# Raw-engine pipeline for the embedding gather, two interaction layers and top tower, with hand-placed semaphores

A Trainium2 kernel in raw Bass, reviewed for correctness before it was run.

## The reference

~~~python
import numpy as np
import jax
import jax.numpy as jnp
def _softmax(x, axis=-1):
    return jax.nn.softmax(x, axis=axis)
def _gelu(x):
    return jax.nn.gelu(x, approximate=True)
def _silu(x):
    return jax.nn.silu(x)
def _sigmoid(x):
    return jax.nn.sigmoid(x)
def _layernorm(x, axis=-1, eps=1e-05):
    m = jnp.mean(x, axis=axis, keepdims=True)
    v = jnp.var(x, axis=axis, keepdims=True)
    return (x - m) / jnp.sqrt(v + eps)
def _scatter_add(tgt, idx, src, axis=0):
    return tgt.at[idx].add(src)
def _segment_sum(src, seg, n):
    return jax.ops.segment_sum(src, seg, n)
kernel_name = 'mk_dlrm_tower_d1_rec_r8_3ad142'
def setup_inputs(seed: int=0):
    np.random.seed(seed)
    _w = jnp.asarray
    def _rec_inputs():
        import jax
        import jax.numpy as jnp
        _tk = jax.random.key(seed)
        dense_ctx = jax.random.normal(jax.random.fold_in(_tk, 190), (512, 16), jnp.float32)
        ids = jnp.stack([jax.random.randint(jax.random.fold_in(_tk, 200 + f), (512,), 0, v, jnp.int32) for f, v in enumerate([12500, 1250, 1250, 1250, 12500, 1000, 12500, 12500, 1000, 1000, 125000, 12500, 1250, 1250, 1250, 1000, 1250, 12500, 12500, 1000, 1250, 12500, 1250, 1000, 12500, 125000, 125000, 125000, 1000, 1250, 1250, 12500, 1000, 12500, 1000, 125000, 1000, 125000, 12500])], axis=1)
        tbl_0 = 0.05 * jax.random.normal(jax.random.fold_in(_tk, 500 + 0), (12500, 16), jnp.float32)
        tbl_1 = 0.05 * jax.random.normal(jax.random.fold_in(_tk, 500 + 1), (1250, 16), jnp.float32)
        tbl_2 = 0.05 * jax.random.normal(jax.random.fold_in(_tk, 500 + 2), (1250, 16), jnp.float32)
        tbl_3 = 0.05 * jax.random.normal(jax.random.fold_in(_tk, 500 + 3), (1250, 16), jnp.float32)
        tbl_4 = 0.05 * jax.random.normal(jax.random.fold_in(_tk, 500 + 4), (12500, 16), jnp.float32)
        tbl_5 = 0.05 * jax.random.normal(jax.random.fold_in(_tk, 500 + 5), (1000, 16), jnp.float32)
        tbl_6 = 0.05 * jax.random.normal(jax.random.fold_in(_tk, 500 + 6), (12500, 16), jnp.float32)
        tbl_7 = 0.05 * jax.random.normal(jax.random.fold_in(_tk, 500 + 7), (12500, 16), jnp.float32)
        tbl_8 = 0.05 * jax.random.normal(jax.random.fold_in(_tk, 500 + 8), (1000, 16), jnp.float32)
        tbl_9 = 0.05 * jax.random.normal(jax.random.fold_in(_tk, 500 + 9), (1000, 16), jnp.float32)
        tbl_10 = 0.05 * jax.random.normal(jax.random.fold_in(_tk, 500 + 10), (125000, 16), jnp.float32)
        tbl_11 = 0.05 * jax.random.normal(jax.random.fold_in(_tk, 500 + 11), (12500, 16), jnp.float32)
        tbl_12 = 0.05 * jax.random.normal(jax.random.fold_in(_tk, 500 + 12), (1250, 16), jnp.float32)
        tbl_13 = 0.05 * jax.random.normal(jax.random.fold_in(_tk, 500 + 13), (1250, 16), jnp.float32)
        tbl_14 = 0.05 * jax.random.normal(jax.random.fold_in(_tk, 500 + 14), (1250, 16), jnp.float32)
        tbl_15 = 0.05 * jax.random.normal(jax.random.fold_in(_tk, 500 + 15), (1000, 16), jnp.float32)
        tbl_16 = 0.05 * jax.random.normal(jax.random.fold_in(_tk, 500 + 16), (1250, 16), jnp.float32)
        tbl_17 = 0.05 * jax.random.normal(jax.random.fold_in(_tk, 500 + 17), (12500, 16), jnp.float32)
        tbl_18 = 0.05 * jax.random.normal(jax.random.fold_in(_tk, 500 + 18), (12500, 16), jnp.float32)
        tbl_19 = 0.05 * jax.random.normal(jax.random.fold_in(_tk, 500 + 19), (1000, 16), jnp.float32)
        tbl_20 = 0.05 * jax.random.normal(jax.random.fold_in(_tk, 500 + 20), (1250, 16), jnp.float32)
        tbl_21 = 0.05 * jax.random.normal(jax.random.fold_in(_tk, 500 + 21), (12500, 16), jnp.float32)
        tbl_22 = 0.05 * jax.random.normal(jax.random.fold_in(_tk, 500 + 22), (1250, 16), jnp.float32)
        tbl_23 = 0.05 * jax.random.normal(jax.random.fold_in(_tk, 500 + 23), (1000, 16), jnp.float32)
        tbl_24 = 0.05 * jax.random.normal(jax.random.fold_in(_tk, 500 + 24), (12500, 16), jnp.float32)
        tbl_25 = 0.05 * jax.random.normal(jax.random.fold_in(_tk, 500 + 25), (125000, 16), jnp.float32)
        tbl_26 = 0.05 * jax.random.normal(jax.random.fold_in(_tk, 500 + 26), (125000, 16), jnp.float32)
        tbl_27 = 0.05 * jax.random.normal(jax.random.fold_in(_tk, 500 + 27), (125000, 16), jnp.float32)
        tbl_28 = 0.05 * jax.random.normal(jax.random.fold_in(_tk, 500 + 28), (1000, 16), jnp.float32)
        tbl_29 = 0.05 * jax.random.normal(jax.random.fold_in(_tk, 500 + 29), (1250, 16), jnp.float32)
        tbl_30 = 0.05 * jax.random.normal(jax.random.fold_in(_tk, 500 + 30), (1250, 16), jnp.float32)
        tbl_31 = 0.05 * jax.random.normal(jax.random.fold_in(_tk, 500 + 31), (12500, 16), jnp.float32)
        tbl_32 = 0.05 * jax.random.normal(jax.random.fold_in(_tk, 500 + 32), (1000, 16), jnp.float32)
        tbl_33 = 0.05 * jax.random.normal(jax.random.fold_in(_tk, 500 + 33), (12500, 16), jnp.float32)
        tbl_34 = 0.05 * jax.random.normal(jax.random.fold_in(_tk, 500 + 34), (1000, 16), jnp.float32)
        tbl_35 = 0.05 * jax.random.normal(jax.random.fold_in(_tk, 500 + 35), (125000, 16), jnp.float32)
        tbl_36 = 0.05 * jax.random.normal(jax.random.fold_in(_tk, 500 + 36), (1000, 16), jnp.float32)
        tbl_37 = 0.05 * jax.random.normal(jax.random.fold_in(_tk, 500 + 37), (125000, 16), jnp.float32)
        tbl_38 = 0.05 * jax.random.normal(jax.random.fold_in(_tk, 500 + 38), (12500, 16), jnp.float32)
        _rk = jax.random.fold_in(_tk, 7)
        W_top1 = 0.0606339 * jax.random.normal(jax.random.fold_in(_tk, 801), (272, 512), jnp.float32)
        W_top2 = 0.0441942 * jax.random.normal(jax.random.fold_in(_tk, 802), (512, 256), jnp.float32)
        W_top3 = 0.0625 * jax.random.normal(jax.random.fold_in(_tk, 803), (256, 1), jnp.float32)
        b_top1 = jnp.zeros((512,), jnp.float32)
        b_top2 = jnp.zeros((256,), jnp.float32)
        return (dense_ctx, ids, tbl_0, tbl_1, tbl_2, tbl_3, tbl_4, tbl_5, tbl_6, tbl_7, tbl_8, tbl_9, tbl_10, tbl_11, tbl_12, tbl_13, tbl_14, tbl_15, tbl_16, tbl_17, tbl_18, tbl_19, tbl_20, tbl_21, tbl_22, tbl_23, tbl_24, tbl_25, tbl_26, tbl_27, tbl_28, tbl_29, tbl_30, tbl_31, tbl_32, tbl_33, tbl_34, tbl_35, tbl_36, tbl_37, tbl_38, W_top1, b_top1, W_top2, b_top2, W_top3)
    dense_ctx, ids, tbl_0, tbl_1, tbl_2, tbl_3, tbl_4, tbl_5, tbl_6, tbl_7, tbl_8, tbl_9, tbl_10, tbl_11, tbl_12, tbl_13, tbl_14, tbl_15, tbl_16, tbl_17, tbl_18, tbl_19, tbl_20, tbl_21, tbl_22, tbl_23, tbl_24, tbl_25, tbl_26, tbl_27, tbl_28, tbl_29, tbl_30, tbl_31, tbl_32, tbl_33, tbl_34, tbl_35, tbl_36, tbl_37, tbl_38, W_top1, b_top1, W_top2, b_top2, W_top3 = _rec_inputs()
    def _L0_rec_setup():
        import jax, jax.numpy as jnp
        import numpy as np
        B, F0, D = (256, 39, 16)
        H1, H2 = (128, 128)
        key = jax.random.key(seed)
        k1, k2, k3 = jax.random.split(key, 3)
        x = jax.random.normal(k1, (B, F0, D), dtype=jnp.float32)
        def xavier(k, out_c, in_c):
            bound = np.sqrt(6.0 / (in_c + out_c)).astype(np.float32)
            return jax.random.uniform(k, (out_c, in_c, 1), dtype=jnp.float32, minval=-bound, maxval=bound)
        W0 = xavier(k2, H1, F0 * F0)
        W1 = xavier(k3, H2, F0 * H1)
        return {'input': x, 'W0': W0, 'W1': W1}
    _L0_rec_all = _L0_rec_setup()
    _L0_rec_in = {k: v for k, v in _L0_rec_all.items() if k in ('W0', 'W1')}
    del _L0_rec_all
    return {'dense_ctx': dense_ctx, 'ids': ids, 'tbl_0': tbl_0, 'tbl_1': tbl_1, 'tbl_2': tbl_2, 'tbl_3': tbl_3, 'tbl_4': tbl_4, 'tbl_5': tbl_5, 'tbl_6': tbl_6, 'tbl_7': tbl_7, 'tbl_8': tbl_8, 'tbl_9': tbl_9, 'tbl_10': tbl_10, 'tbl_11': tbl_11, 'tbl_12': tbl_12, 'tbl_13': tbl_13, 'tbl_14': tbl_14, 'tbl_15': tbl_15, 'tbl_16': tbl_16, 'tbl_17': tbl_17, 'tbl_18': tbl_18, 'tbl_19': tbl_19, 'tbl_20': tbl_20, 'tbl_21': tbl_21, 'tbl_22': tbl_22, 'tbl_23': tbl_23, 'tbl_24': tbl_24, 'tbl_25': tbl_25, 'tbl_26': tbl_26, 'tbl_27': tbl_27, 'tbl_28': tbl_28, 'tbl_29': tbl_29, 'tbl_30': tbl_30, 'tbl_31': tbl_31, 'tbl_32': tbl_32, 'tbl_33': tbl_33, 'tbl_34': tbl_34, 'tbl_35': tbl_35, 'tbl_36': tbl_36, 'tbl_37': tbl_37, 'tbl_38': tbl_38, 'W_top1': W_top1, 'b_top1': b_top1, 'W_top2': W_top2, 'b_top2': b_top2, 'W_top3': W_top3, 'L0_rec_W0': _L0_rec_in['W0'], 'L0_rec_W1': _L0_rec_in['W1']}
def reference(dense_ctx, ids, tbl_0, tbl_1, tbl_2, tbl_3, tbl_4, tbl_5, tbl_6, tbl_7, tbl_8, tbl_9, tbl_10, tbl_11, tbl_12, tbl_13, tbl_14, tbl_15, tbl_16, tbl_17, tbl_18, tbl_19, tbl_20, tbl_21, tbl_22, tbl_23, tbl_24, tbl_25, tbl_26, tbl_27, tbl_28, tbl_29, tbl_30, tbl_31, tbl_32, tbl_33, tbl_34, tbl_35, tbl_36, tbl_37, tbl_38, W_top1, b_top1, W_top2, b_top2, W_top3, L0_rec_W0, L0_rec_W1):
    import jax
    import jax.numpy as jnp
    def _L0_rec_ref(input, W0, W1):
        import jax, jax.numpy as jnp
        import numpy as np
        B, F0, D = (256, 39, 16)
        H1, H2 = (128, 128)
        x0 = input
        h = input
        outs = []
        for W in (W0, W1):
            Hout, P, _ = W.shape
            Hk = h.shape[1]
            Wr = W[:, :, 0].reshape(Hout, x0.shape[1], Hk)
            h = jnp.einsum('bfd,bqd,hfq->bhd', x0, h, Wr)
            outs.append(h)
        result = jnp.concatenate(outs, axis=1)
        return jnp.sum(result, axis=2)
    e = jnp.stack([tbl_0[ids[:, 0]], tbl_1[ids[:, 1]], tbl_2[ids[:, 2]], tbl_3[ids[:, 3]], tbl_4[ids[:, 4]], tbl_5[ids[:, 5]], tbl_6[ids[:, 6]], tbl_7[ids[:, 7]], tbl_8[ids[:, 8]], tbl_9[ids[:, 9]], tbl_10[ids[:, 10]], tbl_11[ids[:, 11]], tbl_12[ids[:, 12]], tbl_13[ids[:, 13]], tbl_14[ids[:, 14]], tbl_15[ids[:, 15]], tbl_16[ids[:, 16]], tbl_17[ids[:, 17]], tbl_18[ids[:, 18]], tbl_19[ids[:, 19]], tbl_20[ids[:, 20]], tbl_21[ids[:, 21]], tbl_22[ids[:, 22]], tbl_23[ids[:, 23]], tbl_24[ids[:, 24]], tbl_25[ids[:, 25]], tbl_26[ids[:, 26]], tbl_27[ids[:, 27]], tbl_28[ids[:, 28]], tbl_29[ids[:, 29]], tbl_30[ids[:, 30]], tbl_31[ids[:, 31]], tbl_32[ids[:, 32]], tbl_33[ids[:, 33]], tbl_34[ids[:, 34]], tbl_35[ids[:, 35]], tbl_36[ids[:, 36]], tbl_37[ids[:, 37]], tbl_38[ids[:, 38]]], axis=1)
    z = _L0_rec_ref(e, L0_rec_W0, L0_rec_W1)
    z = z.reshape(z.shape[0], -1)
    h = jnp.concatenate([z, dense_ctx], axis=1)
    h = jnp.maximum(h @ W_top1 + b_top1, 0.0)
    h = jnp.maximum(h @ W_top2 + b_top2, 0.0)
    y = h @ W_top3
    return y
_drawn_inputs = setup_inputs
def setup_inputs(seed=0):
    import zlib
    import numpy as np
    out = dict(_drawn_inputs(seed))
    spreads = {'b_top1': (0.0, 0.1), 'b_top2': (0.0, 0.1)}
    factors = {'tbl_0': 6.811,
     'tbl_1': 6.339,
     'tbl_2': 6.936,
     'tbl_3': 6.997,
     'tbl_4': 7.158,
     'tbl_5': 7.419,
     'tbl_6': 7.14,
     'tbl_7': 6.802,
     'tbl_8': 7.506,
     'tbl_9': 7.294,
     'tbl_10': 7.485,
     'tbl_11': 6.758,
     'tbl_12': 7.351,
     'tbl_13': 7.32,
     'tbl_14': 7.467,
     'tbl_15': 6.84,
     'tbl_16': 6.471,
     'tbl_17': 7.84,
     'tbl_18': 7.454,
     'tbl_19': 7.258,
     'tbl_20': 6.94,
     'tbl_21': 7.46,
     'tbl_22': 7.398,
     'tbl_23': 7.227,
     'tbl_24': 6.363,
     'tbl_25': 7.055,
     'tbl_26': 7.067,
     'tbl_27': 6.992,
     'tbl_28': 7.308,
     'tbl_29': 7.238,
     'tbl_30': 6.669,
     'tbl_31': 6.927,
     'tbl_32': 7.16,
     'tbl_33': 6.827,
     'tbl_34': 7.499,
     'tbl_35': 7.608,
     'tbl_36': 7.305,
     'tbl_37': 6.441,
     'tbl_38': 6.579,
     'L0_rec_W1': 8.0}
    for name, (base, spread) in spreads.items():
        noise = np.random.default_rng([zlib.crc32(name.encode()), seed]).standard_normal(out[name].shape)
        drawn = base * np.exp(spread * noise) if base else spread * noise
        out[name] = jnp.asarray(drawn.astype(out[name].dtype))
    for name, factor in factors.items():
        out[name] = (out[name] * factor).astype(out[name].dtype)
    return out
~~~

## The kernel

A first version; none has passed the check yet.

The kernel computes the whole recommendation tower for 512 samples in four batch tiles, using the symmetry of the first interaction layer to cut its field pairs to twenty cyclic differences packed into seven tiles. First-layer products are split into high and low fp32r parts so that three fast matmuls stand in for a full fp32 one. The second layer is summed over the embedding dimension through per-sample Gram matrices. Its work and the MLP of one tile are spread over slots beside the first layer of the next tile, with every engine ordered by explicit semaphores.

~~~python
from contextlib import ExitStack
import numpy as np
import concourse.bass as bass
from concourse import mybir
F32 = mybir.dt.float32
F32R = mybir.dt.float32r
I32 = mybir.dt.int32
U32 = mybir.dt.uint32
ALU = mybir.AluOpType
ACT = mybir.ActivationFunctionType
P = 128
BATCH = 512
FIELDS = 39
DIM = 16
HID = 128
DENSE = 16
TOP1 = 512
TOP2 = 256
BTILES = BATCH // P
BLOCKS = 3
ROWS = BLOCKS * FIELDS
FANS = 2
PLAIN = tuple(-FANS * BLOCKS * a % FIELDS for a in range(4))
STACKS = FANS + len(PLAIN)
TILES = ((0, 0, 3), (1, 0, 3), (0, 1, 3), (1, 1, 3), (0, 2, 3), (1, 2, 3), (0, 3, 2))
NT = len(TILES)
def covered_differences():
    out = []
    for fan, plain, blocks in TILES:
        for j in range(blocks):
            gap = (fan * BLOCKS + j - PLAIN[plain]) % FIELDS
            out.append(min(gap, FIELDS - gap))
    return sorted(out)
assert covered_differences() == list(range(FIELDS // 2 + 1))
CHUNK_D = 4
CHUNKS = DIM // CHUNK_D
COLS = CHUNK_D * P
STEPS = BTILES * CHUNKS
SLOTS = CHUNKS * NT
GROUP = P // DIM
GROUPS = P // GROUP
XF = FIELDS + 1
PAIRS = (NT + 1) // 2
P_RING = 2
SPLIT_RING = 5
XT_SLOT = (0, 1)
H_SLOT = (2, 8, 12, 16)
G_SLOT = 5
Z2_SLOT = 21
Z2_PARTS = ((0, 8), (8, 16), (16, 24), (24, 32), (32, FIELDS))
MLP1_SLOT = Z2_SLOT + len(Z2_PARTS)
MLP2_SLOT = MLP1_SLOT + 1
assert MLP2_SLOT < SLOTS
WT_BANKS = (FIELDS + 3) // 4
def build(nc, ids, tables, dense, w0, w1, wt1, b1, wt2, b2, wt3, out):
    with ExitStack() as ctx:
        def sb(name, shape, dt=F32):
            return ctx.enter_context(nc.sbuf_tensor(name, shape, dt))
        def bank(name):
            return ctx.enter_context(nc.psum_tensor(name, [P, 512], F32))
        def sem(name):
            return ctx.enter_context(nc.semaphore(name))
        idx = sb("idx", [P, BTILES, FIELDS], I32)
        x_rows = sb("x_rows", [P, 2, FIELDS * DIM])
        x_wide = sb("x_wide", [P, (4 + FANS * BLOCKS) * FIELDS * DIM])
        ident = sb("ident", [P, P])
        stacks = sb("stacks", [P, 2 * P * DIM + 2 * COLS])
        pairs = sb("pairs", [P, P_RING, 2, COLS])
        pairs_hi = sb("pairs_hi", [P, SPLIT_RING, 2, COLS], F32R)
        pairs_lo = sb("pairs_lo", [P, SPLIT_RING, 2, COLS], F32R)
        w0_hi = sb("w0_hi", [P, NT, P], F32R)
        w0_lo = sb("w0_lo", [P, NT, P], F32R)
        w1_t = sb("w1_t", [P, FIELDS, P])
        h1 = sb("h1", [P, 2, P * DIM])
        h1_rows = sb("h1_rows", [P, 2, 4, P])
        x_cols = sb("x_cols", [P, GROUPS, XF])
        x_diag = sb("x_diag", [P, GROUPS, GROUP * XF])
        gram = sb("gram", [P, XF, P])
        z2_sb = sb("z2_sb", [P, P])
        dense_sb = sb("dense_sb", [P, BTILES, DENSE])
        dense_t = sb("dense_t", [DENSE, BATCH])
        wt1_z = sb("wt1_z", [P, 2, TOP1])
        wt1_d = sb("wt1_d", [DENSE, TOP1])
        wt2_sb = sb("wt2_sb", [P, TOP1 // P, TOP2])
        wt3_sb = sb("wt3_sb", [P, TOP2 // P])
        b1_sb = sb("b1_sb", [P, TOP1 // P])
        b2_sb = sb("b2_sb", [P, TOP2 // P])
        hid1 = sb("hid1", [P, TOP1 // P, P])
        hid2 = sb("hid2", [P, TOP2 // P, P])
        y_sb = sb("y_sb", [1, BATCH])
        x_rep = x_wide[:, 0:4 * FIELDS * DIM].rearrange("p (f d) -> p f d", d=DIM)
        x_fan = x_wide[:, 4 * FIELDS * DIM:].rearrange("p (f d) -> p f d", d=DIM)
        def fan0_tile(tile):
            return stacks[:, (tile % 2) * P * DIM:(tile % 2 + 1) * P * DIM]
        def fan_chunk(fan, s, rows):
            if fan == 0:
                c = s % CHUNKS
                by_d = fan0_tile(s // CHUNKS)[0:rows].rearrange("p (b d) -> p d b", d=DIM)
                return by_d[:, c * CHUNK_D:(c + 1) * CHUNK_D, :]
            at = 2 * P * DIM + (s % 2) * COLS
            return stacks[0:rows, at:at + COLS].rearrange("p (d b) -> p d b", b=P)
        wsym = x_wide[:, 0:4 * FIELDS * FIELDS].rearrange("p (f q) -> p f q", q=2 * FIELDS)
        w0_raw = stacks[:, 0:FIELDS * FIELDS].rearrange("p (f q) -> p f q", q=FIELDS)
        w0_tiles = stacks[:, 2048:2048 + NT * ROWS].rearrange("p (n r) -> p n r", r=ROWS)
        w1_raw = gram[:].rearrange("p f q -> p (f q)")[:, 0:FIELDS * HID].rearrange(
            "p (f q) -> p f q", q=HID)
        T = [bank("stack_bank0"), bank("stack_bank1")]
        L = [bank("layer1_bank0"), bank("layer1_bank1")]
        H = bank("h1_rows_bank")
        G = [bank("gram_bank0"), bank("gram_bank1")]
        M = bank("tower_bank")
        ids_in = sem("ids_in")
        w0_in = sem("w0_in")
        w1_in = sem("w1_in")
        small_in = sem("small_in")
        x_landed = [sem(f"x_landed{t}") for t in range(BTILES)]
        ident_zero = sem("ident_zero")
        ident_done = sem("ident_done")
        sym_done = sem("sym_done")
        w0_tiled = sem("w0_tiled")
        consts_done = sem("consts_done")
        w0_turned = sem("w0_turned")
        w0_hi_done = sem("w0_hi_done")
        w0_lo_done = sem("w0_lo_done")
        w1_turned = sem("w1_turned")
        w1_kept_act = sem("w1_kept_act")
        w1_kept_dve = sem("w1_kept_dve")
        dense_turned = sem("dense_turned")
        dense_kept = sem("dense_kept")
        x_rep_done = sem("x_rep_done")
        x_fan_done = sem("x_fan_done")
        stack_turned = sem("stack_turned")
        stack_kept = sem("stack_kept")
        pairs_done = sem("pairs_done")
        hi_done = sem("hi_done")
        lo_done = sem("lo_done")
        tile_used = sem("tile_used")
        layer1_done = sem("layer1_done")
        h1_kept = sem("h1_kept")
        xcols_turned = sem("xcols_turned")
        xcols_kept = sem("xcols_kept")
        xdiag_in = [sem("xdiag_in0"), sem("xdiag_in1")]
        rows_turned = sem("rows_turned")
        rows_kept = sem("rows_kept")
        gram_done = sem("gram_done")
        gram_kept = sem("gram_kept")
        z2_done = sem("z2_done")
        z2_kept = sem("z2_kept")
        top1_done = sem("top1_done")
        top1_kept = sem("top1_kept")
        top2_done = sem("top2_done")
        top2_kept = sem("top2_kept")
        y_done = sem("y_done")
        y_kept = sem("y_kept")
        y_out = sem("y_out")
        SMALL_LOADS = 7
        def w1_bank(n):
            return (L + G)[n % 4]
        def w1_count(n):
            return min(4, FIELDS - 4 * n)
        def kept_before(n, parity):
            return (n - parity) // 2 + 1
        def pair_slot(s, pair):
            return (s * PAIRS + pair) % SPLIT_RING
        block = ctx.enter_context(nc.Block())
        @block.sync
        def _(sp):
            sp.dma_start(idx[:], ids).then_inc(ids_in, 16)
            sp.dma_start(w0_raw, w0).then_inc(w0_in, 16)
            sp.dma_start(w1_raw, w1).then_inc(w1_in, 16)
            sp.dma_start(dense_sb[:], dense.rearrange("(t p) c -> p t c", p=P)).then_inc(small_in, 16)
            sp.dma_start(wt1_z[:], wt1[0:2 * HID, :].rearrange("(k p) n -> p k n", p=P)).then_inc(small_in, 16)
            sp.dma_start(wt1_d[:], wt1[2 * HID:2 * HID + DENSE, :]).then_inc(small_in, 16)
            sp.dma_start(wt2_sb[:], wt2.rearrange("(k p) n -> p k n", p=P)).then_inc(small_in, 16)
            sp.dma_start(wt3_sb[:], wt3).then_inc(small_in, 16)
            sp.dma_start(b1_sb[:], b1).then_inc(small_in, 16)
            sp.dma_start(b2_sb[:], b2).then_inc(small_in, 16)
            for u in range(BTILES):
                for half in range(2):
                    g0, g1 = half * GROUPS // 2, (half + 1) * GROUPS // 2
                    sp.wait_ge(xcols_kept, 2 * u + half + 1)
                    if u:
                        sp.wait_ge(gram_done, (u - 1) * GROUPS + g1)
                    else:
                        sp.wait_ge(consts_done, 2)
                    for b in range(GROUP):
                        rows = slice(b * DIM, (b + 1) * DIM)
                        sp.dma_start(x_diag[rows, g0:g1, b * XF:(b + 1) * XF],
                                     x_cols[rows, g0:g1, :]).then_inc(xdiag_in[half], 16)
            sp.wait_ge(y_kept, BTILES)
            sp.dma_start(out, y_sb[:]).then_inc(y_out, 16)
            sp.wait_ge(y_out, 16)
        @block.gpsimd
        def _(pool):
            nc.gpsimd.memset(ident[:], 0.0).then_inc(ident_zero, 1)
            pool.wait_ge(ident_zero, 1)
            nc.gpsimd.affine_select(out=ident[:], in_=ident[:], compare_op=ALU.not_equal, fill=1.0,
                                    base=0, pattern=[[-1, P]], channel_multiplier=1).then_inc(ident_done, 1)
            pool.wait_ge(ids_in, 16)
            for t in range(BTILES):
                if t >= 2:
                    pool.wait_ge(x_rep_done, t - 1)
                for f in range(FIELDS):
                    nc.gpsimd.indirect_dma_start(
                        out=x_rows[:, t % 2, f * DIM:(f + 1) * DIM], out_offset=None, in_=tables[f],
                        in_offset=bass.IndirectOffsetOnAxis(ap=idx[:, t, f:f + 1].bitcast(U32), axis=0),
                    ).then_inc(x_landed[t], 16)
        @block.scalar
        def _(act):
            act.wait_ge(w0_turned, 2)
            nc.scalar.activation(w0_hi[0:ROWS, 0:4, :], T[0][0:ROWS, :].rearrange("p (n h) -> p n h", h=HID),
                                 ACT.Copy).then_inc(w0_hi_done, 1)
            nc.scalar.activation(w0_hi[0:ROWS, 4:NT, :],
                                 T[1][0:ROWS, 0:3 * HID].rearrange("p (n h) -> p n h", h=HID),
                                 ACT.Copy).then_inc(w0_hi_done, 1)
            for n in range(0, WT_BANKS, 2):
                act.wait_ge(w1_turned, n + 1)
                nc.scalar.activation(w1_t[:, 4 * n:4 * n + w1_count(n), :],
                                     w1_bank(n)[:, 0:w1_count(n) * HID].rearrange("p (n h) -> p n h", h=HID),
                                     ACT.Copy).then_inc(w1_kept_act, 1)
            act.wait_ge(dense_turned, 1)
            nc.scalar.activation(dense_t[:], H[0:DENSE, :], ACT.Copy).then_inc(dense_kept, 1)
            def rotate_fields(t, fan):
                act.wait_ge(x_rep_done, t + 1)
                at = x_rep[:, fan * BLOCKS, 0:1]
                rotated = bass.AP(tensor=at.tensor, offset=at.offset,
                                  ap=[list(at.ap[0]), [DIM, BLOCKS], [1, FIELDS * DIM]])
                nc.scalar.activation(
                    x_fan[:, fan * ROWS:(fan + 1) * ROWS, :].rearrange("p (j f) d -> p j (f d)", j=BLOCKS),
                    rotated, ACT.Copy).then_inc(x_fan_done, 1)
            def keep_fan(s, fan):
                act.wait_ge(stack_turned, STACKS * s + fan + 1)
                if s >= 2:
                    act.wait_ge(pairs_done, NT * (s - 1))
                if fan == 0 and s >= 2 * CHUNKS and s % CHUNKS == 0:
                    act.wait_ge(xcols_turned, 2 * (s // CHUNKS - 1))
                nc.scalar.activation(fan_chunk(fan, s, ROWS),
                                     T[fan][0:ROWS, :].rearrange("p (d b) -> p d b", b=P),
                                     ACT.Copy).then_inc(stack_kept, 1)
            def round_pairs(s, pair):
                tiles = min(2, NT - 2 * pair)
                rows = FIELDS * TILES[2 * pair][2]
                at = s * PAIRS + pair
                act.wait_ge(pairs_done, NT * s + 2 * pair + tiles)
                if at >= SPLIT_RING:
                    old = at - SPLIT_RING
                    act.wait_ge(tile_used, NT * (old // PAIRS) + min(2 * (old % PAIRS) + 2, NT))
                nc.scalar.activation(pairs_hi[0:rows, pair_slot(s, pair), 0:tiles, :],
                                     pairs[0:rows, (s * PAIRS + pair) % P_RING, 0:tiles, :],
                                     ACT.Copy).then_inc(hi_done, 1)
            def side(u, k):
                if k in XT_SLOT:
                    half = k - XT_SLOT[0]
                    g0 = half * GROUPS // 2
                    act.wait_ge(xcols_turned, 2 * u + half + 1)
                    if u:
                        act.wait_ge(xdiag_in[half], 16 * GROUP * u)
                    else:
                        act.wait_ge(consts_done, 2)
                    nc.scalar.activation(
                        x_cols[:, g0:g0 + GROUPS // 2, 0:FIELDS],
                        M[:, 0:GROUPS // 2 * FIELDS].rearrange("p (g f) -> p g f", f=FIELDS),
                        ACT.Copy).then_inc(xcols_kept, 1)
                if G_SLOT <= k < G_SLOT + GROUPS:
                    g = k - G_SLOT
                    act.wait_ge(gram_done, u * GROUPS + g + 1)
                    if u and g == 0:
                        act.wait_ge(top1_done, u)
                    nc.scalar.activation(
                        gram[:, :, g * GROUP:(g + 1) * GROUP].rearrange("p f b -> p b f"),
                        G[g % 2][:, 0:GROUP * XF].rearrange("p (b f) -> p b f", f=XF),
                        ACT.Copy).then_inc(gram_kept, 1)
                if k == MLP1_SLOT:
                    act.wait_ge(top1_done, u + 1)
                    if u == 0:
                        act.wait_ge(small_in, 16 * SMALL_LOADS)
                    else:
                        act.wait_ge(top2_done, u)
                    for m in range(TOP1 // P):
                        nc.scalar.activation(hid1[:, m, :], M[:, m * P:(m + 1) * P], ACT.Relu,
                                             bias=b1_sb[:, m:m + 1]).then_inc(top1_kept, 1)
                if k == MLP2_SLOT:
                    act.wait_ge(top2_done, u + 1)
                    if u:
                        act.wait_ge(y_done, u)
                    for m in range(TOP2 // P):
                        nc.scalar.activation(hid2[:, m, :], M[:, m * P:(m + 1) * P], ACT.Relu,
                                             bias=b2_sb[:, m:m + 1]).then_inc(top2_kept, 1)
            for s in range(-1, STEPS + CHUNKS):
                if s + 1 < STEPS and (s + 1) % CHUNKS == 0:
                    rotate_fields((s + 1) // CHUNKS, 0)
                    rotate_fields((s + 1) // CHUNKS, 1)
                for n in range(NT):
                    if s + 1 < STEPS:
                        if n < FANS:
                            keep_fan(s + 1, n)
                        if n >= 3:
                            round_pairs(s + 1, n - 3)
                    if s >= CHUNKS:
                        side(s // CHUNKS - 1, s % CHUNKS * NT + n)
        @block.vector
        def _(dve):
            nc.vector.memset(x_diag[:], 0.0).then_inc(consts_done, 1)
            nc.vector.memset(x_cols[:], 1.0).then_inc(consts_done, 1)
            dve.wait_ge(w0_in, 16)
            corner = wsym[:, 0:FIELDS, 0:FIELDS]
            nc.vector.tensor_tensor(corner, w0_raw, w0_raw.rearrange("p f q -> p q f"), ALU.add).then_inc(sym_done, 1)
            dve.wait_ge(sym_done, 1)
            diagonal = bass.AP(tensor=corner.tensor, offset=corner.offset,
                               ap=[list(corner.ap[0]), [2 * FIELDS + 1, FIELDS]])
            nc.vector.tensor_scalar(diagonal, diagonal, 0.5, None, ALU.mult).then_inc(sym_done, 1)
            dve.wait_ge(sym_done, 2)
            nc.vector.tensor_copy(wsym[:, 0:FIELDS, FIELDS:2 * FIELDS], corner).then_inc(sym_done, 1)
            dve.wait_ge(sym_done, 3)
            nc.vector.tensor_copy(wsym[:, FIELDS:2 * FIELDS, :], wsym[:, 0:FIELDS, :]).then_inc(sym_done, 1)
            for n, (fan, plain, blocks) in enumerate(TILES):
                dve.wait_ge(sym_done, 4)
                at = wsym[:, fan * BLOCKS, PLAIN[plain]:PLAIN[plain] + 1]
                rows = bass.AP(tensor=at.tensor, offset=at.offset,
                               ap=[list(at.ap[0]), [2 * FIELDS, blocks], [2 * FIELDS + 1, FIELDS]])
                nc.vector.tensor_copy(w0_tiles[:, n, 0:blocks * FIELDS].rearrange("p (j f) -> p j f", j=blocks),
                                      rows).then_inc(w0_tiled, 1)
            dve.wait_ge(w0_hi_done, 1)
            nc.vector.tensor_tensor(w0_lo[0:ROWS, 0:4, :], T[0][0:ROWS, :].rearrange("p (n h) -> p n h", h=HID),
                                    w0_hi[0:ROWS, 0:4, :].bitcast(F32), ALU.subtract).then_inc(w0_lo_done, 1)
            dve.wait_ge(w0_hi_done, 2)
            nc.vector.tensor_tensor(w0_lo[0:ROWS, 4:NT, :],
                                    T[1][0:ROWS, 0:3 * HID].rearrange("p (n h) -> p n h", h=HID),
                                    w0_hi[0:ROWS, 4:NT, :].bitcast(F32), ALU.subtract).then_inc(w0_lo_done, 1)
            for n in range(1, WT_BANKS, 2):
                dve.wait_ge(w1_turned, n + 1)
                nc.vector.tensor_copy(w1_t[:, 4 * n:4 * n + w1_count(n), :],
                                      w1_bank(n)[:, 0:w1_count(n) * HID].rearrange("p (n h) -> p n h", h=HID)
                                      ).then_inc(w1_kept_dve, 1)
            def repeat_fields(t):
                dve.wait_ge(x_landed[t], 16 * FIELDS)
                if t:
                    dve.wait_ge(stack_turned, STACKS * CHUNKS * t)
                nc.vector.tensor_copy(x_rep.rearrange("p (r f) d -> p r (f d)", r=4),
                                      x_rows[:, t % 2:t % 2 + 1, :].to_broadcast([P, 4, FIELDS * DIM])
                                      ).then_inc(x_rep_done, 1)
            def form_pairs(s, n):
                fan, plain, blocks = TILES[n]
                rows = blocks * FIELDS
                at = s * PAIRS + n // 2
                dve.wait_ge(stack_kept, FANS * s + fan + 1)
                dve.wait_ge(stack_turned, STACKS * s + FANS + plain + 1)
                if at >= P_RING:
                    dve.wait_ge(hi_done, at - P_RING + 1)
                    dve.wait_ge(lo_done, at - P_RING + 1)
                nc.vector.tensor_tensor(
                    pairs[0:rows, at % P_RING, n % 2, :].rearrange("p (d b) -> p d b", b=P),
                    T[plain % 2][0:rows, :].rearrange("p (d b) -> p d b", b=P),
                    fan_chunk(fan, s, rows), ALU.mult).then_inc(pairs_done, 1)
            def rest_pairs(s, pair):
                tiles = min(2, NT - 2 * pair)
                rows = FIELDS * TILES[2 * pair][2]
                slot = pair_slot(s, pair)
                dve.wait_ge(hi_done, s * PAIRS + pair + 1)
                nc.vector.tensor_tensor(
                    pairs_lo[0:rows, slot, 0:tiles, :], pairs[0:rows, (s * PAIRS + pair) % P_RING, 0:tiles, :],
                    pairs_hi[0:rows, slot, 0:tiles, :].bitcast(F32), ALU.subtract).then_inc(lo_done, 1)
            def keep_h1(s):
                t, c = divmod(s, CHUNKS)
                dve.wait_ge(layer1_done, s + 1)
                if t >= 2 and c == 0:
                    dve.wait_ge(rows_turned, 4 * (t - 1))
                dst = h1[:, t % 2, :].rearrange("p (b d) -> p d b", d=DIM)[:, c * CHUNK_D:(c + 1) * CHUNK_D, :]
                nc.vector.tensor_copy(dst, L[s % 2][:].rearrange("p (d b) -> p d b", b=P)).then_inc(h1_kept, 1)
            def side(u, k):
                if k in H_SLOT:
                    j = H_SLOT.index(k)
                    dve.wait_ge(rows_turned, 4 * u + j + 1)
                    if 4 * u + j >= 2:
                        dve.wait_ge(gram_done, 4 * (4 * u + j - 1))
                    nc.vector.tensor_copy(h1_rows[:, j % 2, :, :],
                                          H[:].rearrange("p (g q) -> p g q", q=HID)).then_inc(rows_kept, 1)
                if k == MLP1_SLOT:
                    dve.wait_ge(z2_done, u + 1)
                    if u:
                        dve.wait_ge(top1_done, u)
                    nc.vector.tensor_copy(z2_sb[:], M[:, 0:P]).then_inc(z2_kept, 1)
                if k == SLOTS:
                    dve.wait_ge(y_done, u + 1)
                    nc.vector.tensor_copy(y_sb[0:1, u * P:(u + 1) * P], M[0:1, 0:P]).then_inc(y_kept, 1)
            for s in range(-1, STEPS + CHUNKS):
                if s + 1 < STEPS and (s + 1) % CHUNKS == 0:
                    repeat_fields((s + 1) // CHUNKS)
                if 1 <= s <= STEPS:
                    keep_h1(s - 1)
                for n in range(NT):
                    if s + 1 < STEPS:
                        if n == 2:
                            form_pairs(s + 1, 0)
                            form_pairs(s + 1, 1)
                        if n == 3:
                            form_pairs(s + 1, 2)
                            form_pairs(s + 1, 3)
                            rest_pairs(s + 1, 0)
                        if n == 4:
                            form_pairs(s + 1, 4)
                            form_pairs(s + 1, 5)
                            rest_pairs(s + 1, 1)
                        if n == 5:
                            form_pairs(s + 1, 6)
                            rest_pairs(s + 1, 2)
                        if n == 6:
                            rest_pairs(s + 1, 3)
                    if s >= CHUNKS:
                        k = s % CHUNKS * NT + n
                        if k == 0 and s >= 2 * CHUNKS:
                            side(s // CHUNKS - 2, SLOTS)
                        side(s // CHUNKS - 1, k)
            side(BTILES - 1, SLOTS)
        @block.tensor
        def _(pe):
            pe.wait_ge(ident_done, 1)
            pe.wait_ge(w0_tiled, NT)
            for n, (fan, plain, blocks) in enumerate(TILES):
                last = nc.tensor.transpose(T[n // 4][0:blocks * FIELDS, (n % 4) * P:(n % 4 + 1) * P],
                                           w0_tiles[:, n, 0:blocks * FIELDS], ident[:])
                if n in (3, NT - 1):
                    last.then_inc(w0_turned, 1)
            pe.wait_ge(w1_in, 16)
            for n in range(WT_BANKS):
                if n >= 4:
                    pe.wait_ge(w1_kept_dve if n % 2 else w1_kept_act, kept_before(n - 4, n % 2))
                for j in range(w1_count(n)):
                    last = nc.tensor.transpose(w1_bank(n)[:, j * P:(j + 1) * P], w1_raw[:, 4 * n + j, :], ident[:])
                last.then_inc(w1_turned, 1)
            pe.wait_ge(small_in, 16 * SMALL_LOADS)
            for t in range(BTILES):
                last = nc.tensor.transpose(H[0:DENSE, t * P:(t + 1) * P], dense_sb[:, t, :], ident[:])
            last.then_inc(dense_turned, 1)
            def turn_stack(s, n):
                t, c = divmod(s, CHUNKS)
                if s == 0 and n == 0:
                    pe.wait_ge(w0_lo_done, 2)
                if n < FANS and s:
                    pe.wait_ge(pairs_done, NT * (s - 1) + (6, NT)[n])
                elif FANS <= n < 2 * FANS:
                    pe.wait_ge(stack_kept, FANS * s + n - FANS + 1)
                elif n >= 2 * FANS:
                    pe.wait_ge(pairs_done, NT * s + FANS * (n - 2 * FANS + 1))
                if c == 0 and n < FANS:
                    pe.wait_ge(x_fan_done, FANS * t + n + 1)
                wide, first = (x_fan, n * ROWS) if n < FANS else (x_rep, PLAIN[n - FANS])
                for j in range(CHUNK_D):
                    last = nc.tensor.transpose(T[n % 2][0:ROWS, j * P:(j + 1) * P],
                                               wide[:, first:first + ROWS, c * CHUNK_D + j], ident[:])
                last.then_inc(stack_turned, 1)
            def layer1(s, n):
                rows = TILES[n][2] * FIELDS
                slot = pair_slot(s, n // 2)
                if n == 0 and s >= 2:
                    pe.wait_ge(h1_kept, s - 1)
                if n == 0 and s < 2:
                    pe.wait_ge(w1_kept_act, (WT_BANKS + 1) // 2)
                    pe.wait_ge(w1_kept_dve, WT_BANKS // 2)
                if n % 2 == 0:
                    pe.wait_ge(lo_done, s * PAIRS + n // 2 + 1)
                acc = L[s % 2][:]
                hi, lo = pairs_hi[0:rows, slot, n % 2, :], pairs_lo[0:rows, slot, n % 2, :]
                nc.tensor.matmul(acc, w0_hi[0:rows, n, :], hi, start=(n == 0), stop=False)
                nc.tensor.matmul(acc, w0_hi[0:rows, n, :], lo, start=False, stop=False)
                last = nc.tensor.matmul(acc, w0_lo[0:rows, n, :], hi, start=False, stop=(n == NT - 1))
                last.then_inc(tile_used, 1)
            def side(u, k):
                if k in XT_SLOT:
                    half = k - XT_SLOT[0]
                    if half:
                        pe.wait_ge(xcols_kept, 2 * u + 1)
                    elif u:
                        pe.wait_ge(y_kept, u)
                    for g in range(GROUPS // 2):
                        at = (half * GROUPS // 2 + g) * P
                        last = nc.tensor.transpose(M[:, g * FIELDS:(g + 1) * FIELDS],
                                                   fan0_tile(u)[0:FIELDS, at:at + P], ident[0:FIELDS, 0:FIELDS])
                    last.then_inc(xcols_turned, 1)
                if k in H_SLOT:
                    j = H_SLOT.index(k)
                    if j == 0:
                        pe.wait_ge(h1_kept, CHUNKS * (u + 1))
                    if u == 0 and j == 0:
                        pe.wait_ge(dense_kept, 1)
                    elif 4 * u + j:
                        pe.wait_ge(rows_kept, 4 * u + j)
                    for g in range(4):
                        at = (4 * j + g) * P
                        last = nc.tensor.transpose(H[:, g * P:(g + 1) * P], h1[:, u % 2, at:at + P], ident[:])
                    last.then_inc(rows_turned, 1)
                if G_SLOT <= k < G_SLOT + GROUPS:
                    g = k - G_SLOT
                    if g % 4 == 0:
                        pe.wait_ge(rows_kept, 4 * u + g // 4 + 1)
                    if g % (GROUPS // 2) == 0:
                        pe.wait_ge(xdiag_in[g // (GROUPS // 2)], 16 * GROUP * (u + 1))
                    if GROUPS * u + g >= 2:
                        pe.wait_ge(gram_kept, GROUPS * u + g - 1)
                    nc.tensor.matmul(G[g % 2][:, 0:GROUP * XF], h1_rows[:, g // 4 % 2, g % 4, :], x_diag[:, g, :],
                                     start=True, stop=True).then_inc(gram_done, 1)
                if Z2_SLOT <= k < Z2_SLOT + len(Z2_PARTS):
                    f0, f1 = Z2_PARTS[k - Z2_SLOT]
                    if f0 == 0:
                        pe.wait_ge(gram_kept, GROUPS * (u + 1))
                        pe.wait_ge(xcols_kept, 2 * u + 2)
                    for f in range(f0, f1):
                        last = nc.tensor.matmul(M[:, 0:P], w1_t[:, f, :], gram[:, f, :],
                                                start=(f == 0), stop=(f == FIELDS - 1))
                    if f1 == FIELDS:
                        last.then_inc(z2_done, 1)
                if k == MLP1_SLOT:
                    pe.wait_ge(z2_kept, u + 1)
                    for m in range(TOP1 // P):
                        cols = slice(m * P, (m + 1) * P)
                        nc.tensor.matmul(M[:, cols], wt1_z[:, 0, cols], gram[:, FIELDS, :], start=True, stop=False)
                        nc.tensor.matmul(M[:, cols], wt1_z[:, 1, cols], z2_sb[:], start=False, stop=False)
                        last = nc.tensor.matmul(M[:, cols], wt1_d[:, cols], dense_t[:, u * P:(u + 1) * P],
                                                start=False, stop=True)
                    last.then_inc(top1_done, 1)
                if k == MLP2_SLOT:
                    pe.wait_ge(top1_kept, TOP1 // P * (u + 1))
                    for m in range(TOP2 // P):
                        cols = slice(m * P, (m + 1) * P)
                        for j in range(TOP1 // P):
                            last = nc.tensor.matmul(M[:, cols], wt2_sb[:, j, cols], hid1[:, j, :],
                                                    start=(j == 0), stop=(j == TOP1 // P - 1))
                    last.then_inc(top2_done, 1)
                if k == SLOTS:
                    pe.wait_ge(top2_kept, TOP2 // P * (u + 1))
                    for j in range(TOP2 // P):
                        last = nc.tensor.matmul(M[0:1, 0:P], wt3_sb[:, j:j + 1], hid2[:, j, :],
                                                start=(j == 0), stop=(j == TOP2 // P - 1))
                    last.then_inc(y_done, 1)
            for s in range(-1, STEPS + CHUNKS):
                for n in range(NT):
                    if 0 <= s < STEPS:
                        layer1(s, n)
                    if s + 1 < STEPS and n < STACKS:
                        turn_stack(s + 1, n)
                    if s >= CHUNKS:
                        k = s % CHUNKS * NT + n
                        if k == 0 and s >= 2 * CHUNKS:
                            side(s // CHUNKS - 2, SLOTS)
                        side(s // CHUNKS - 1, k)
            side(BTILES - 1, SLOTS)
def kernel(**inputs):
    import concourse.bacc as _bacc
    from concourse.bass_utils import run_bass_kernel_spmd as _run
    nc = _bacc.Bacc("TRN2", target_bir_lowering=False, num_devices=1)
    arrays = {}
    def dram(name, a, dt=F32):
        arrays[name] = np.ascontiguousarray(a)
        return nc.dram_tensor(name, arrays[name].shape, dt, kind="ExternalInput").ap()
    ids = dram("ids", np.asarray(inputs["ids"]).reshape(BTILES, P, FIELDS).transpose(1, 0, 2), I32)
    tables = [dram(f"tbl_{f}", inputs[f"tbl_{f}"]) for f in range(FIELDS)]
    dense = dram("dense", inputs["dense_ctx"])
    w0 = dram("w0", np.asarray(inputs["L0_rec_W0"]).reshape(HID, FIELDS, FIELDS))
    w1 = dram("w1", np.asarray(inputs["L0_rec_W1"]).reshape(HID, FIELDS, HID))
    wt1 = dram("wt1", inputs["W_top1"])
    b1 = dram("b1", np.asarray(inputs["b_top1"]).reshape(TOP1 // P, P).T)
    wt2 = dram("wt2", inputs["W_top2"])
    b2 = dram("b2", np.asarray(inputs["b_top2"]).reshape(TOP2 // P, P).T)
    wt3 = dram("wt3", np.asarray(inputs["W_top3"]).reshape(TOP2 // P, P).T)
    out = nc.dram_tensor("y", (1, BATCH), F32, kind="ExternalOutput").ap()
    build(nc, ids, tables, dense, w0, w1, wt1, b1, wt2, b2, wt3, out)
    r = _run(nc, [arrays], core_ids=[0])
    return np.asarray(r.results[0]["y"]).reshape(BATCH, 1)
~~~

## The check

The check is the build for the chip, then a run in the instruction-level simulator with its race detector on. The run must end, and the outputs must be finite and agree with the reference within bounds. The ways it can end:

A. it passes
B. a data race: two accesses to the same memory (SBUF, PSUM or DRAM) that nothing orders, a PSUM bank conflict among them
C. a semaphore race: a wait that different increments can meet, or an increment or clear that is not ordered with a wait and can change what the wait sees
D. deadlock or hang: instructions wait on each other for ever, whether the build finds the cycle, the simulator stops, or the run times out
E. NaN or inf turns up in an output or on the way
F. wrong values: finite, but they differ from the reference by more than the check allows
G. a read of memory that was never written or still holds another tile's data, or an access out of bounds
H. the build refuses the kernel: no space, an operand or instruction that the hardware rules do not allow, or a check of the builder such as low-precision accumulation
I. the chip stops the program with an error

## The review, before the run

**Space.** The SBUF tensors total about 210,064 bytes per partition. The Trainium skill's SBUF page leaves about 208 KiB (212,992 bytes), so they fit narrowly. Eight `[P, 512]` fp32 banks fill PSUM exactly.

**Setup aliasing.** `wsym` lies under `x_rep`/`x_fan`, `w0_raw` and `w0_tiles` under `stacks`, and `w1_raw` under `gram`. DVE waits on `w0_hi_done` before `repeat_fields(0)`, which follows `w0_turned` and `w0_tiled`. PE waits for `w0_lo_done` 2 before reusing T. These reuses are ordered.

**Indices.** Tile weights reach row 43 and column 71 of the 78x78 `wsym`. The largest plain stack slice is 33+117=150 of 156 fields. The diagonal is halved, so each unordered pair is counted once.

**Uninitialised read.** Tile 6 has two blocks, so its transpose writes `T[1][0:78, 256:384]`. The ACT copy reads `T[1][0:ROWS, 0:3 * HID]` with ROWS = 117, so rows 78 to 116 of those columns were never written. The NaN enters `w0_hi` and `w0_lo` rows 78 and up of tile 6. `layer1` uses only `0:rows` = 78 there, so the NaN reaches no result. It matters only if the simulator refuses the read or the intermediate NaN itself.

**T banks.** Fan stacks use T0/T1, then plains 0/1, then plains 2/3. The waits on `stack_kept`, on `pairs_done` 7s+2 and 7s+4, and on `(6, NT)[n]` cover each last reader. No bank collision is visible.

**Pair rings.** `pairs` has depth two and is guarded by `hi_done` and `lo_done`. The split ring has depth five and is guarded by `tile_used`. ACT's wait carries over to DVE through `hi_done`. These are safe.

**DMA counts.** `small_in` is awaited at its full 7x16, `x_landed[t]` at 39x16, and `xdiag_in[half]` at 128 per tile. No partial count is ambiguous.

**First-layer completion deserves the least trust.** `keep_h1(s)` starts with `dve.wait_ge(layer1_done, s + 1)`. The only signal at the end of `layer1` is `last.then_inc(tile_used, 1)`, issued once per tile. Looking for every increment on PE gives `w0_turned`, `w1_turned`, `dense_turned`, `stack_turned`, `tile_used`, `xcols_turned`, `rows_turned`, `gram_done`, `z2_done`, `top1_done`, `top2_done` and `y_done`. No engine increments `layer1_done`, so it stays at 0.

The stall with numbers:
- DVE forms the pairs of steps 0 and 1 in trips s=-1 and s=0, so `pairs_done` = 14 and `lo_done` = 8. At s=1 it calls `keep_h1(0)` before any new pairs and waits for `layer1_done` >= 1.
- PE finishes all seven tiles of step 0 and proceeds into s=1. `turn_stack(2, 4)` needs `pairs_done` >= 16, which only DVE can supply. PE stops with `tile_used` = 12.
- ACT keeps both fans of step 2 and then stops in `round_pairs(2, 0)`, also at `pairs_done` >= 16.
- The Pool queue stops before the fourth gather, where it needs `x_rep_done` >= 2. SP stops at `xcols_kept` >= 1.

All five queues are then blocked and nothing can raise the semaphore. The value wanted already exists as `tile_used` >= NT*(s+1), but the code does not wait on it.

**Later stages.** The Gram, second-layer and MLP code is never reached, so its banks and counts cannot decide the first failure.

**Numerics.** Dropping only the low-by-low product is reasonable, and fp32 is used elsewhere.

**Build.** The fp32r operands are written as F32R and bitcast only for DVE reads. No DVE instruction reads two PSUM tensors. Pool touches no PSUM.

Chances: A 1%, B 2%, C 1%, D 77%, E 7%, F 1%, G 7%, H 3%, I 1%.

Forecast: D

## The result

The version read memory that it had not written, or went out of bounds.

~~~text
RuntimeError: Attempt to read data for psum tensor stack_bank1 (id: 2) accessed memory that's partially uninitialized
~~~

## The repair

A later version passed the same check. Against the failing version:

~~~diff
--- before.py
+++ after.py
@@ -135,7 +135,6 @@
         hi_done = sem("hi_done")
         lo_done = sem("lo_done")
         tile_used = sem("tile_used")
-        layer1_done = sem("layer1_done")
         h1_kept = sem("h1_kept")
         xcols_turned = sem("xcols_turned")
         xcols_kept = sem("xcols_kept")
@@ -154,6 +153,12 @@
         y_kept = sem("y_kept")
         y_out = sem("y_out")
         SMALL_LOADS = 7
+        W0_PARTS = ((0, 4), (4, NT - 1), (NT - 1, NT))
+        def tile_rows(n):
+            return TILES[n][2] * FIELDS
+        def w0_bank(n0, n1):
+            cols = T[n0 // 4][0:tile_rows(n0), (n0 % 4) * HID:(n0 % 4 + n1 - n0) * HID]
+            return cols.rearrange("p (n h) -> p n h", h=HID)
         def w1_bank(n):
             return (L + G)[n % 4]
         def w1_count(n):
@@ -208,11 +213,9 @@
         @block.scalar
         def _(act):
             act.wait_ge(w0_turned, 2)
-            nc.scalar.activation(w0_hi[0:ROWS, 0:4, :], T[0][0:ROWS, :].rearrange("p (n h) -> p n h", h=HID),
-                                 ACT.Copy).then_inc(w0_hi_done, 1)
-            nc.scalar.activation(w0_hi[0:ROWS, 4:NT, :],
-                                 T[1][0:ROWS, 0:3 * HID].rearrange("p (n h) -> p n h", h=HID),
-                                 ACT.Copy).then_inc(w0_hi_done, 1)
+            for n0, n1 in W0_PARTS:
+                nc.scalar.activation(w0_hi[0:tile_rows(n0), n0:n1, :], w0_bank(n0, n1),
+                                     ACT.Copy).then_inc(w0_hi_done, 1)
             for n in range(0, WT_BANKS, 2):
                 act.wait_ge(w1_turned, n + 1)
                 nc.scalar.activation(w1_t[:, 4 * n:4 * n + w1_count(n), :],
@@ -320,13 +323,11 @@
                                ap=[list(at.ap[0]), [2 * FIELDS, blocks], [2 * FIELDS + 1, FIELDS]])
                 nc.vector.tensor_copy(w0_tiles[:, n, 0:blocks * FIELDS].rearrange("p (j f) -> p j f", j=blocks),
                                       rows).then_inc(w0_tiled, 1)
-            dve.wait_ge(w0_hi_done, 1)
-            nc.vector.tensor_tensor(w0_lo[0:ROWS, 0:4, :], T[0][0:ROWS, :].rearrange("p (n h) -> p n h", h=HID),
-                                    w0_hi[0:ROWS, 0:4, :].bitcast(F32), ALU.subtract).then_inc(w0_lo_done, 1)
-            dve.wait_ge(w0_hi_done, 2)
-            nc.vector.tensor_tensor(w0_lo[0:ROWS, 4:NT, :],
-                                    T[1][0:ROWS, 0:3 * HID].rearrange("p (n h) -> p n h", h=HID),
-                                    w0_hi[0:ROWS, 4:NT, :].bitcast(F32), ALU.subtract).then_inc(w0_lo_done, 1)
+            for i, (n0, n1) in enumerate(W0_PARTS):
+                dve.wait_ge(w0_hi_done, 1 if i == 0 else len(W0_PARTS))
+                nc.vector.tensor_tensor(w0_lo[0:tile_rows(n0), n0:n1, :], w0_bank(n0, n1),
+                                        w0_hi[0:tile_rows(n0), n0:n1, :].bitcast(F32),
+                                        ALU.subtract).then_inc(w0_lo_done, 1)
             for n in range(1, WT_BANKS, 2):
                 dve.wait_ge(w1_turned, n + 1)
                 nc.vector.tensor_copy(w1_t[:, 4 * n:4 * n + w1_count(n), :],
@@ -362,7 +363,7 @@
                     pairs_hi[0:rows, slot, 0:tiles, :].bitcast(F32), ALU.subtract).then_inc(lo_done, 1)
             def keep_h1(s):
                 t, c = divmod(s, CHUNKS)
-                dve.wait_ge(layer1_done, s + 1)
+                dve.wait_ge(tile_used, NT * (s + 1))
                 if t >= 2 and c == 0:
                     dve.wait_ge(rows_turned, 4 * (t - 1))
                 dst = h1[:, t % 2, :].rearrange("p (b d) -> p d b", d=DIM)[:, c * CHUNK_D:(c + 1) * CHUNK_D, :]
@@ -435,7 +436,7 @@
             def turn_stack(s, n):
                 t, c = divmod(s, CHUNKS)
                 if s == 0 and n == 0:
-                    pe.wait_ge(w0_lo_done, 2)
+                    pe.wait_ge(w0_lo_done, len(W0_PARTS))
                 if n < FANS and s:
                     pe.wait_ge(pairs_done, NT * (s - 1) + (6, NT)[n])
                 elif FANS <= n < 2 * FANS:
~~~

## Which parts matter

Each of these was run through the same check:

- only the part of the repair at lines 157 to 157 (from `def w1_bank(n):`) of the failing version: read memory that it had not written, or went out of bounds, as before
- only the part of the repair at lines 365 to 365 (from `dve.wait_ge(layer1_done, s + 1)`) of the failing version: read memory that it had not written, or went out of bounds, as before
- the repair without its part at lines 138 to 138 (from `layer1_done = sem("layer1_done")`) of the failing version: passed the check
- the repair without its part at lines 211 to 215 (from `nc.scalar.activation(w0_hi[0:ROWS, 0:4, :], T[0][0:ROWS, :].rearrange(`) of the failing version: read memory that it had not written, or went out of bounds, as before
- the repair without its part at lines 323 to 329 (from `dve.wait_ge(w0_hi_done, 1)`) of the failing version: read memory that it had not written, or went out of bounds, as before
- the repair without its part at lines 438 to 438 (from `pe.wait_ge(w0_lo_done, 2)`) of the failing version: passed the check

## Why

**The cause.** `TILES` ends with `(0, 3, 2)`, so the last of its seven tiles has two blocks, while the other six have three. PE turns each tile with `T[n // 4][0:blocks * FIELDS, (n % 4) * P:(n % 4 + 1) * P]`. For n = 4 and 5 this fills partitions 0 to 116 of `T[1]`, columns 0 to 255. For n = 6 it fills only 2 * 39 = 78 partitions, 0 to 77, of columns 256 to 383. Nothing writes `T[1]` earlier, so partitions 78 to 116 of those 128 columns have not been written by this kernel.

ACT then copies all three tiles in one instruction, reading `T[1][0:ROWS, 0:3 * HID]`. `ROWS` is 3 * 39 = 117 and `3 * HID` is 384. The rectangle therefore takes in a corner of 39 partitions by 128 columns that was never written. `T[1]` is `bank("stack_bank1")`, and the tool reports that `stack_bank1` was "partially uninitialized".

**Order of events.** ACT waits for `w0_turned` to reach 2, copies `T[0]` (fully written over 117 partitions), then makes the wide read of `T[1]`. DVE makes the same wide read in its second subtraction, but only after `dve.wait_ge(w0_hi_done, 2)`, which needs ACT's second copy to finish. ACT's read therefore comes first. The message does not name the instruction; this follows from the waits.

**What removes it.** `W0_PARTS` splits the work into tiles 0 to 3, 4 to 5, and 6 alone. `tile_rows(6)` is 78, so `w0_bank` gives the third part only partitions 0 to 77. Both the ACT copy and the DVE subtraction must change. With either one left as it was, the check still reports a read of unwritten memory. This is a cure: every element read is now written. No needed value is lost, because `layer1` takes `w0_hi[0:rows, n, :]` and `w0_lo[0:rows, n, :]` with 78 rows for that tile.

**What does not matter to it.**
- The helper definitions alone change nothing in the run.
- Restoring the declaration of `layer1_done` still passes.
- Leaving PE's wait at `w0_lo_done` 2 still passes. In code order, DVE makes all the `w0_lo` writes before `repeat_fields(0)`. That raises `x_rep_done`, which lets ACT raise `x_fan_done`, and `turn_stack(0, 0)` and `turn_stack(0, 1)` wait for that before writing T. The larger count states the dependency directly, but the run passes without it.

**A second fault.** `keep_h1` waits on `layer1_done`, which no line increments, so DVE could not pass its first call, in trip s=1. The repair waits for `tile_used` to reach `NT * (s + 1)`, a count that PE does raise. Changing that line alone still fails as before, because the read happens during setup, ahead of the first `keep_h1`. The repair without that line was not run, so the hang rests on the code alone.

**Not settled.** The outcomes for the partial runs are given without their tool text, so it is not shown which instruction or tensor each one stopped at.

## On a chip

The stray read itself should do no harm: the Trainium skill's PSUM page says that a kernel starts with whatever data the previous one left there, so old values would land in rows of `w0_hi` and `w0_lo` that `layer1` never reads, as the code shows. The unraised `layer1_done` would stop the kernel on a chip as well; this rests on the code and was not run.

## The review in hindsight

The review found the exact cause, with the right bank, partitions 78 to 116 and columns 256 to 383, and then chose another letter. Its closing sentence there, "It matters only if the simulator refuses the read or the intermediate NaN itself.", is true, and what went wrong is the weight given to it: having shown that the value reaches no result, the review left open whether the read is allowed at all, and gave G 7%.

The order of the two faults was visible in the code. The wide read sits near the head of ACT's program, after `act.wait_ge(w0_turned, 2)` and before any loop trip. The wait on `layer1_done` is first met in trip s=1, as the review itself counted. Once the read is taken as a possible failure, it must come first.

Its account of `layer1_done` agrees with the code, and the repair replaces that wait. It is a second fault that this run never reached.

## What to carry to other kernels

When one instruction copies several packed tiles out of a PSUM bank, compare its rectangle with the union of what the producers wrote, the short last tile above all. That later code ignores the extra rows does not excuse the read: the check here refused it, and it had to be narrowed in each engine that repeated it. When two faults are found, place them in execution order before naming the first failure.
